# A change to a kernel

A Trainium2 kernel in raw Bass. Each change is traced through the code before it is run; then its result is given, and at the end why.

## The inputs

From the reference program:

~~~python
kernel_name = 'mk_xattn_seq_d1_seqx_r2_432b35'
~~~

The reference program's inputs, by name, type and shape:

~~~text
x: float32 [16, 256, 512]
ctx_1024: float32 [16, 256, 512]
fside_BxSx2_0: float32 [16, 256, 2]
fside_BxS2x2_0: float32 [16, 256, 2]
mask_BxS2_bf1: bool [16, 256]
L0_xattn_q_norm_g: float32 [512]
L0_xattn_q_norm_b: float32 [512]
L0_xattn_kv_norm_g: float32 [512]
L0_xattn_kv_norm_b: float32 [512]
L0_xattn_in_proj_w: float32 [1536, 512]
L0_xattn_in_proj_b: float32 [1536]
L0_xattn_out_proj_w: float32 [512, 512]
L0_xattn_out_proj_b: float32 [512]
L0_xattn_spatial_scale: float32 [16]
L0_xattn_spatial_offset: float32 [16]
L0_xattn_mlp_norm_g: float32 [512]
L0_xattn_mlp_norm_b: float32 [512]
L0_xattn_mlp_w1: float32 [2048, 512]
L0_xattn_mlp_b1: float32 [2048]
L0_xattn_mlp_w2: float32 [512, 2048]
L0_xattn_mlp_b2: float32 [512]
~~~

## The kernel

This version passes the check below.

~~~python
from contextlib import ExitStack
import concourse.bass as bass
from concourse import mybir
F32 = mybir.dt.float32
F32R = mybir.dt.float32r
BF16 = mybir.dt.bfloat16
F16 = mybir.dt.float16
U8 = mybir.dt.uint8
ALU = mybir.AluOpType
ACT = mybir.ActivationFunctionType
P = 128
LN_EPS = 1e-05
P_SCALE = 2.0 ** 14
HI, LO = 0, 1
PASSES = ((HI, HI), (HI, LO), (LO, HI))
V_SCALE = 2.0 ** 10
TINY = 1e-30
class Signal:
    def __init__(self, sem, step=1):
        self.sem, self.step, self.count = sem, step, 0
class Queue:
    def __init__(self):
        self.ops, self.seen = [], {}
    def wait(self, *marks):
        for mark in marks:
            if mark is None:
                continue
            signal, value = mark
            if self.seen.get(id(signal), 0) < value:
                self.seen[id(signal)] = value
                self.ops.append(lambda e, s=signal.sem, v=value: e.wait_ge(s, v))
    def do(self, make, signal=None):
        if signal is None:
            self.ops.append(make)
            return None
        signal.count += signal.step
        self.ops.append(lambda e, s=signal: make(e).then_inc(s.sem, s.step))
        return signal, signal.count
    def run(self, engine):
        for op in self.ops:
            op(engine)
def build_block(nc, x, ctx, tok_xy, q_xy, mask, w_qkv, w_o, w_1, w_2, cols, b_o, b_2, sp_scale, sp_offset, out, x1_dram):
    B, L, D = x.shape
    T = ctx.shape[1]
    H = sp_scale.shape[1]
    HD = D // H
    FF = w_1.shape[1]
    KT = D // P
    LC, TC = L // P, T // P
    HG, HPG = H // 4, 4
    MT = FF // P
    N_ITEMS = B * H
    GROUP_TOK = 512
    N_GROUPS = B * L // GROUP_TOK
    GT = GROUP_TOK // P
    SCORE_SCALE = float(HD) ** -0.5
    assert (L, T, D, HD, KT, HG) == (256, 256, 512, 32, 4, 4)
    es = ExitStack()
    with es:
        ARENA, ARENA_END = 16512, 229344
        at, top = {}, [ARENA]
        def sb(name, shape, dt, off=None):
            size = mybir.dt.size(dt)
            for n in shape[1:]:
                size *= n
            if off is None:
                off = top[0]
                top[0] += (size + 31) // 32 * 32
                assert top[0] <= ARENA_END, (name, top[0])
            at[name] = off
            return nc.alloc_sbuf_tensor_at(name, shape, dt, offset=off)
        ident = sb("ident", [P, P], F32)
        cols_sb = sb("cols", [P, cols.shape[1]], F32)
        scale_neg = sb("scale_neg", [P, H], F32)
        offset_sb = sb("offset", [P, H], F32)
        q_neg = sb("q_neg", [P, B * LC * 2], F32)
        gq = sb("gq", [P, KT], F32)
        bias_qkv = sb("bias_qkv", [P, 12], F32)
        neg_half = sb("neg_half", [P, 4], F32)
        stats = sb("stats", [P, 4, 6], F32)
        mean_var = sb("mean_var", [P, 4, 2], F32)
        var_eps = sb("var_eps", [P, 4], F32)
        rstd = sb("rstd", [P, 4], F32)
        b_o_sb = sb("b_o", [P, D], F32)
        SOFT_RING, PT_RING, STACK_RING, DIST_RING = 7, 6, 3, 4
        row_stats = sb("row_stats", [P, 3, SOFT_RING, LC], F32)
        neg_max, row_sum, row_inv = [row_stats[:, i, :, :] for i in range(3)]
        attn_y = sb("attn_y", [P, L], F32)
        x1_t = sb("x1_t", [P, D], F32)
        w_qkv_sb = sb("w_qkv_sb", [P, 2, KT, 3 * D], F32R)
        xT = sb("xT", [P, 2, 2, 2, KT, L], F32R)
        raw = sb("raw", [P, 4, D], F32)
        tok_rows = sb("tok_rows", [P, 2, T], F32)
        sq = sb("sq", [P, LC, T], F32)
        stack = sb("stack", [P, STACK_RING, HPG, 2, L], F32R)
        qk_parts = sb("qk_parts", [P, 3, 2, L], F32R)
        v_scale = sb("v_scale", [P, D], F32)
        soft = sb("soft", [P, SOFT_RING, LC, T], F32)
        pT = sb("pT", [P, PT_RING, 2, TC * L], F16)
        v_parts = sb("v_parts", [P, 2, TC, 2, D], F16)
        dist = sb("dist", [P, DIST_RING, LC, T], F32)
        attnT = sb("attnT", [P, 2, 2, HG, L], F32R)
        w_o_sb = sb("w_o_sb", [P, 2, KT, D], F32R)
        mask_u8 = sb("mask_u8", [P, T], U8)
        mask_row = sb("mask_row", [P, 2, T], F32)
        w_stage = [sb(f"w_stage{i}", [P, KT, D], F32, off) for i, off in enumerate((at["attnT"], at["attnT"] + KT * D * 4, at["pT"]))]
        w_v_square = sb("w_v_square", [P, KT, D], F32R, at["w_o_sb"])
        row_at = at["w_o_sb"] + KT * D * 4
        bias_row = [sb(f"bias_row{i}", [P, D], F32, off) for i, off in enumerate((row_at, row_at + D * 4, at["dist"] + 2 * LC * T * 4))]
        w_v_scaled = sb("w_v_scaled", [P, KT, D], F32, at["w_o_sb"])
        inv_row = sb("inv_row", [P, D], F32, row_at + 2 * D * 4)
        v_norm = sb("v_norm", [P, D], F32, at["pT"] + KT * D * 4)
        bias_w = sb("bias_w", [P, 3 * KT], F32)
        v_inv = sb("v_inv", [P, KT], F32)
        ones = sb("ones", [P, P], F32R)
        CHUNKS, CHUNK = MT // 4, 4
        chunk_bytes = 2 * KT * CHUNK * P * 4
        w_1_sb = [sb(f"w_1_{c}", [P, 2, KT, CHUNK * P], F32R, at["w_qkv_sb"] + c * chunk_bytes) for c in range(CHUNKS)]
        w_2_at = (at["stack"] + chunk_bytes // 2, at["soft"], at["soft"] + chunk_bytes, at["w_o_sb"])
        w_2_sb = [sb(f"w_2_{c}", [P, 2, CHUNK, D], F32R, off) for c, off in enumerate(w_2_at)]
        w_1_raw = [sb(f"w_1_raw{c}", [P, KT, CHUNK * P], F32, at[f"w_1_{c}"] + chunk_bytes // 2) for c in range(CHUNKS)]
        w_2_raw = [sb(f"w_2_raw{c}", [P, CHUNK, D], F32, off + chunk_bytes // 2) for c, off in enumerate(w_2_at)]
        hT = [sb(f"hT{g}", [P, 2, KT, GROUP_TOK], F32R, off)
              for g, off in enumerate((at["w_qkv_sb"] + CHUNKS * chunk_bytes, at["attnT"]))]
        x1_g = [sb(f"x1_g{g}", [P, GT, D], F32, off) for g, off in enumerate((at["raw"], at["soft"] + 2 * chunk_bytes))]
        x1_n = sb("x1_n", [P, 2, D], F32, at["tok_rows"])
        b_2_sb = sb("b_2", [P, D], F32, at["x1_g1"] + GT * D * 4)
        hid_bytes = 2 * GROUP_TOK * 4
        hid = [sb(f"hid{i}", [P, 2, GROUP_TOK], F32R, off)
               for i, off in enumerate((at["stack"], at["stack"] + hid_bytes, at["qk_parts"]))]
        gelu = sb("gelu", [P, 2, GROUP_TOK], F32, at["qk_parts"] + hid_bytes)
        assert at["w_1_0"] + CHUNKS * chunk_bytes + 2 * KT * GROUP_TOK * 4 <= at["raw"] and at["b_2"] + D * 4 <= at["attnT"]
        assert at["w_2_0"] + chunk_bytes <= at["qk_parts"] and at["gelu"] + 2 * GROUP_TOK * 4 <= at["soft"]
        def bank(name):
            return es.enter_context(nc.psum_tensor(name, [P, 512], F32))
        ps_s = [bank("ps_s0"), bank("ps_s1")]
        ps_pt = [bank("ps_pt0"), bank("ps_pt1")]
        ps_pv = bank("ps_pv")
        ps_tr = bank("ps_tr")
        ps_qk = bank("ps_qk")
        ps_vo = bank("ps_vo")
        def sig(name, step=1):
            return Signal(es.enter_context(nc.semaphore(name)), step)
        def dsig(name):
            return sig(name, 16)
        pe, act, dve, pool, sp = Queue(), Queue(), Queue(), Queue(), Queue()
        s_cols, s_small, s_bo = dsig("s_cols"), dsig("s_small"), dsig("s_bo")
        cols_in = sp.do(lambda e: e.dma_start(cols_sb[:], cols), s_cols)
        G_Q, B_Q, G_KV, B_KV, B_IN, G_M, B_M, B_1 = 0, 4, 8, 12, 16, 28, 32, 36
        s_id, s_cst = sig("s_id"), sig("s_cst")
        SMALL = ((scale_neg[:], sp_scale.to_broadcast([P, H])), (offset_sb[:], sp_offset.to_broadcast([P, H])), (q_neg[:], q_xy))
        pool.wait(pool.do(lambda e: e.memset(ident[:], 0.0), s_id))
        ident_done = pool.do(lambda e: e.affine_select(out=ident[:], in_=ident[:], compare_op=ALU.not_equal, fill=1.0,
                                                       base=0, pattern=[[-1, P]], channel_multiplier=1), s_id)
        pool.wait(ident_done)
        ones_done = pool.do(lambda e: e.memset(stack[96:97, :, :, 0, :].bitcast(F32), 1.0), s_id)
        pool.wait(ones_done)
        ones128_done = pool.do(lambda e: e.memset(ones[:].bitcast(F32), 1.0), s_id)
        half_done = pool.do(lambda e: e.memset(neg_half[:], -0.5), s_id)
        dve.wait(cols_in)
        gq_done = dve.do(lambda e: e.tensor_scalar(gq[:], cols_sb[:, G_Q:G_Q + KT], SCORE_SCALE, None, ALU.mult), s_cst)
        s_raw = [dsig(f"s_raw{i}") for i in range(4)]
        s_st, s_ag, s_ve, s_rs, s_ap = sig("s_st"), sig("s_ag"), sig("s_ve"), sig("s_rs"), sig("s_ap")
        s_xtr, s_xhi, s_xlo = sig("s_xtr"), sig("s_xhi"), sig("s_xlo")
        s_qk, s_qkhi, s_qklo = sig("s_qk"), sig("s_qkhi"), sig("s_qklo")
        s_stack = [dsig(f"s_stack{i}") for i in range(4)]
        s_v, s_vhi, s_vlo = sig("s_v"), sig("s_vhi"), sig("s_vlo")
        s_xy, s_sq, s_d2, s_dist = dsig("s_xy"), sig("s_sq"), sig("s_d2"), sig("s_dist")
        s_mu, s_mrow = dsig("s_mu"), sig("s_mrow")
        s_bias, s_score, s_max, s_exp, s_inv, s_norm = [sig(n) for n in ("s_bias", "s_score", "s_max", "s_exp", "s_inv", "s_norm")]
        s_t, s_pthi, s_ptlo, s_pv, s_y, s_ahi, s_alo = [sig(n) for n in ("s_t", "s_pthi", "s_ptlo", "s_pv", "s_y", "s_ahi", "s_alo")]
        s_o, s_res, s_x1 = sig("s_o"), dsig("s_res"), sig("s_x1")
        s_x1st = dsig("s_x1st")
        done = {}
        FIRST_USE = ("xlo_last", "qklo_last", "vo_free", "x1st_last", "gy_last")
        def got(*key):
            if key not in done and (key[0] in FIRST_USE or any(i < 0 for i in key[1:])):
                return None
            return done[key]
        CTX, X = 1, 0
        x_rows = x.rearrange("b (c p) d -> (b c) p d", p=P)
        c_rows = ctx.rearrange("b (c p) d -> (b c) p d", p=P)
        SEC_Q, SEC_K, SEC_V, SEC_O = range(4)
        STAGE = {SEC_Q: 1, SEC_K: 0, SEC_V: 2, SEC_O: 0}
        s_w = [dsig(f"s_w{sec}") for sec in range(4)]
        s_wsq, s_wv, s_vnorm2, s_vsc, s_vroot, s_vinv = sig("s_wsq"), sig("s_wv"), sig("s_vnorm2"), sig("s_vsc"), sig("s_vroot"), dsig("s_vinv")
        s_w_hi, s_w_lo = sig("s_w_hi"), sig("s_w_lo")
        s_brow, s_brow_sb, s_bcol = sig("s_brow"), sig("s_brow_sb"), sig("s_bcol")
        s_bcol_in = [dsig(f"s_bcol_in{sec}") for sec in range(3)]
        ps_brow = {SEC_Q: ps_s[0], SEC_K: ps_s[1], SEC_V: ps_pt[0]}
        def small_load():
            for dst, src in SMALL:
                done["small_in",] = sp.do(lambda e, d=dst, s=src: e.dma_start(d, s), s_small)
            done["bo",] = sp.do(lambda e: e.dma_start(b_o_sb[:], b_o.to_broadcast([P, D])), s_bo)
        def small_negate():
            dve.wait(got("small_in"))
            dve.do(lambda e: e.tensor_scalar(scale_neg[:], scale_neg[:], -1.0, None, ALU.mult), s_cst)
            done["small",] = dve.do(lambda e: e.tensor_scalar(q_neg[:], q_neg[:], -1.0, None, ALU.mult), s_cst)
        def weight_load(sec):
            src = w_o if sec == SEC_O else w_qkv[:, sec * D:(sec + 1) * D]
            sp.wait(*(got("wlo", SEC_K), got("brow", SEC_K)) if sec == SEC_O else ())
            done["win", sec] = sp.do(lambda e: e.dma_start(w_stage[STAGE[sec]][:], src.rearrange("(k p) n -> p k n", p=P)), s_w[sec])
        def weight_bias(sec):
            pe.wait(got("win", sec), cols_in)
            b_ln = B_Q if sec == SEC_Q else B_KV
            for k in range(KT):
                mm = lambda e, k=k: e.matmul(
                    ps_brow[sec][0:1, :], cols_sb[:, b_ln + k:b_ln + k + 1],
                    w_stage[STAGE[sec]][:, k, :].rearrange("p (m q) -> p q m", m=KT), start=(k == 0), stop=(k == KT - 1))
                done["brow", sec] = pe.do(mm, s_brow if k == KT - 1 else None)
        def bias_to_columns(sec):
            act.wait(got("brow", sec))
            row = bias_row[sec][0:1, :]
            copied = act.do(lambda e: e.activation(row, ps_brow[sec][0:1, :], ACT.Copy), s_brow_sb)
            sp.wait(copied)
            done["bcol_in", sec] = sp.do(lambda e: e.dma_start(bias_w[:, sec * KT:(sec + 1) * KT], row), s_bcol_in[sec])
        def bias_column(sec):
            part = slice(sec * KT, (sec + 1) * KT)
            dve.wait(got("bcol_in", sec))
            r = dve.do(lambda e: e.tensor_tensor(bias_qkv[:, part], bias_w[:, part], cols_sb[:, B_IN + sec * KT:B_IN + (sec + 1) * KT], ALU.add), s_bcol)
            if sec == SEC_Q:
                dve.wait(r)
                r = dve.do(lambda e: e.tensor_scalar(bias_qkv[:, part], bias_qkv[:, part], SCORE_SCALE, None, ALU.mult), s_bcol)
            done["bcol", sec] = r
        def weight_split(sec, k):
            raw_w = w_v_scaled[:, k, :] if sec == SEC_V else w_stage[STAGE[sec]][:, k, :]
            hi, lo = [w_o_sb[:, part, k, :] if sec == SEC_O else w_qkv_sb[:, part, k, sec * D:(sec + 1) * D] for part in (HI, LO)]
            g = {SEC_Q: gq[:, k:k + 1], SEC_K: cols_sb[:, G_KV + k:G_KV + k + 1]}.get(sec, 1.0)
            if sec == SEC_V:
                act.wait(got("wvs", k))
                dve.wait(got("wvs", k))
            act.wait(got("win", sec), gq_done, *(got(*key) for key in (
                ("wlo", SEC_V), ("bcol_in", SEC_K), ("bcol_in", SEC_Q), ("vinv",)) if sec == SEC_O))
            hi_done = act.do(lambda e: e.activation(hi, raw_w, ACT.Copy, scale=g), s_w_hi)
            dve.wait(hi_done)
            done["wlo", sec] = dve.do(lambda e: e.scalar_tensor_tensor(
                out=lo, in0=raw_w, scalar=g, in1=hi.bitcast(F32), op0=ALU.mult, op1=ALU.subtract), s_w_lo)
        def value_square(k):
            act.wait(got("win", SEC_V), cols_in)
            done["wsq", k] = act.do(lambda e: e.activation(
                w_v_square[:, k, :], w_stage[STAGE[SEC_V]][:, k, :], ACT.Square, scale=cols_sb[:, G_KV + k:G_KV + k + 1]), s_wsq)
        def value_norms():
            pe.wait(got("wsq", KT - 1), ones128_done)
            for k in range(KT):
                mm = lambda e, k=k: e.matmul(ps_pt[1][:], ones[:], w_v_square[:, k, :], start=(k == 0), stop=(k == KT - 1))
                done["vnorm2",] = pe.do(mm, s_vnorm2 if k == KT - 1 else None)
        def value_norm_floor():
            dve.wait(got("vnorm2"))
            done["vfloor",] = dve.do(lambda e: e.tensor_scalar(v_norm[:], ps_pt[1][:], TINY, V_SCALE ** -2, ALU.max, ALU.mult), s_vsc)
        def value_norm_root():
            act.wait(got("vfloor"))
            done["vroot",] = act.do(lambda e: e.activation(v_norm[:], v_norm[:], ACT.Sqrt), s_vroot)
        def value_scales():
            dve.wait(got("vroot"))
            done["vscale",] = dve.do(lambda e: e.reciprocal(v_scale[:], v_norm[:]), s_vsc)
            act.wait(got("vroot"))
            row = act.do(lambda e: e.activation(inv_row[0:1, :].rearrange("o (q m) -> o q m", m=KT),
                                                v_norm[0:1, :].rearrange("o (m q) -> o q m", m=KT), ACT.Copy, scale=1.0 / P_SCALE), s_vroot)
            sp.wait(row)
            done["vinv",] = sp.do(lambda e: e.dma_start(v_inv[:], inv_row[0:1, :]), s_vinv)
        def value_scale_weights(k):
            dve.wait(got("wsq", k), got("vnorm2"), got("vscale"))
            done["wvs", k] = dve.do(lambda e: e.scalar_tensor_tensor(
                out=w_v_scaled[:, k, :], in0=w_stage[STAGE[SEC_V]][:, k, :], scalar=cols_sb[:, G_KV + k:G_KV + k + 1],
                in1=v_scale[:], op0=ALU.mult, op1=ALU.mult), s_wv)
        def load_tile(b, i):
            src = (x_rows if i < 2 else c_rows)[b * 2 + i % 2]
            sp.wait(got("xtr", b - 1, i))
            done["raw", b, i] = sp.do(lambda e: e.dma_start(raw[:, i, :], src), s_raw[i])
        def load_coordinates(b):
            sp.wait(got("sq", b - 1))
            done["xy", b] = sp.do(lambda e: e.dma_start(tok_rows[:], tok_xy[b:b + 1].to_broadcast([P, 2, T])), s_xy)
        def load_mask(b):
            sp.wait(got("mrow_conv", b - 1))
            done["mask", b] = sp.do(lambda e: e.dma_start(mask_u8[96:97, :], mask[b:b + 1, :]), s_mu)
        def norm_stats(b, i):
            dve.wait(got("raw", b, i), got("ap", b - 1, i), got("rstd", b - 1, i // 2))
            st = dve.do(lambda e: e.bn_stats(stats[:, i, :], raw[:, i, :]), s_st)
            dve.wait(st)
            done["ag", b, i] = dve.do(lambda e: e.bn_aggr(mean_var[:, i, :], stats[:, i, :]), s_ag)
        def norm_eps(b, which):
            pair = slice(2 * which, 2 * which + 2)
            dve.wait(got("ag", b, 2 * which + 1), got("rstd", b - 1, which))
            done["ve", b, which] = dve.do(lambda e: e.tensor_scalar(
                var_eps[:, pair], mean_var[:, pair, 1], LN_EPS, None, ALU.add), s_ve)
        def norm_rstd(b, which):
            pair = slice(2 * which, 2 * which + 2)
            pool.wait(got("ve", b, which), half_done, got("ap", b - 1, 2 * which + 1))
            done["rstd", b, which] = pool.do(lambda e: e.tensor_tensor(rstd[:, pair], var_eps[:, pair], neg_half[:, pair], ALU.pow), s_rs)
        def norm_apply(b, i):
            dve.wait(got("rstd", b, i // 2))
            done["ap", b, i] = dve.do(lambda e: e.tensor_scalar(
                raw[:, i, :], raw[:, i, :], mean_var[:, i, 0:1], rstd[:, i:i + 1], ALU.subtract, ALU.mult), s_ap)
        def x_transpose(b, i):
            pe.wait(got("ap", b, i), got("xlo_last"), ident_done)
            for k in range(KT):
                tr = lambda e, i=i, k=k: e.transpose(ps_tr[:, k * P:(k + 1) * P], raw[:, i, k * P:(k + 1) * P], ident[:])
                last = pe.do(tr, s_xtr if k == KT - 1 else None)
            done["xtr", b, i] = last
        def x_parts(b, i):
            ring, which, tok = b % 2, i // 2, (i % 2) * P
            src = ps_tr[:].rearrange("p (k t) -> p k t", k=KT)
            hi = xT[:, ring, which, HI, :, tok:tok + P]
            lo = xT[:, ring, which, LO, :, tok:tok + P]
            act.wait(got("xtr", b, i), got("qk", 4 * (b - 2) + 3, 1), got("vproj", b - 2, 1))
            hi_done = act.do(lambda e, o=hi, s=src: e.activation(o, s, ACT.Copy), s_xhi)
            dve.wait(hi_done)
            done["xlo", b, i] = done["xlo_last",] = dve.do(lambda e, o=lo, s=src, h=hi: e.tensor_tensor(
                o, s, h.bitcast(F32), ALU.subtract), s_xlo)
        def qk_steps(G, which):
            b, hg = divmod(G, HG)
            ring = b % 2
            steps = []
            for k in range(KT):
                for wp, xp in PASSES:
                    first, last = (k, wp, xp) == (0, 0, 0), (k, wp, xp) == (KT - 1,) + PASSES[-1]
                    col = which * D + hg * P
                    mm = lambda e, k=k, wp=wp, xp=xp, f=first, l=last, c=col: e.matmul(
                        ps_qk[:, which * L:(which + 1) * L], w_qkv_sb[:, wp, k, c:c + P], xT[:, ring, which, xp, k, :], start=f, stop=l)
                    def step(mm=mm, f=first, l=last):
                        if f:
                            pe.wait(got("xlo", b, 2 * which + 1), got("qklo_last"), got("wlo", SEC_Q), got("wlo", SEC_K))
                        r = pe.do(mm, s_qk if l else None)
                        if l:
                            done["qk", G, which] = r
                    steps.append(step)
            return steps
        def qk_split(G):
            src, col, hi_of, lo_of = [], [], [], []
            for which in range(2):
                src.append(ps_qk[:, which * L:(which + 1) * L])
                col.append(bias_qkv[:, which * KT + G % HG:which * KT + G % HG + 1])
                his = slice(0, 2) if which else slice(1, 3)
                hi_of.append(qk_parts[:, his, which, :])
                lo_of.append(qk_parts[:, 2 if which else 0, which, :])
            act.wait(got("qk", G, 1), got("stack", G - 1), got("bcol", SEC_Q), got("bcol", SEC_K))
            for which in range(2):
                twice = src[which].rearrange("p (o l) -> p o l", o=1).to_broadcast([P, 2, L])
                hi_done = act.do(lambda e, o=hi_of[which], i=twice, c=col[which]: e.activation(o, i, ACT.Identity, bias=c), s_qkhi)
            dve.wait(hi_done)
            for which in range(2):
                done["qklo", G] = done["qklo_last",] = dve.do(
                    lambda e, o=lo_of[which], i=src[which], h=qk_parts[:, 1, which, :], c=col[which]: e.scalar_tensor_tensor(
                        out=o, in0=i, scalar=c, in1=h.bitcast(F32), op0=ALU.add, op1=ALU.subtract), s_qklo)
        def stack_copies(G):
            b, ring = G // HG, G % STACK_RING
            sp.wait(got("qklo", G), got("score", 4 * (G - STACK_RING) + 3), got("mrow", b), ones_done)
            for j in range(HPG):
                src = qk_parts[32 * j:32 * j + 32, :, :, :].bitcast(F32).rearrange("p r w l -> p r (w l)")
                dst = stack[0:96, ring, j, :, :].bitcast(F32).rearrange("p w l -> p (w l)")
                sp.do(lambda e, d=dst, s=src: e.dma_start(d, s), s_stack[ring])
            dst = stack[96:97, ring, :, 1, :].bitcast(F32)
            src = mask_row[96:97, b % 2, :].rearrange("p (o t) -> p o t", o=1).to_broadcast([1, HPG, T])
            done["stack", G] = sp.do(lambda e: e.dma_start(dst, src), s_stack[ring])
        def mask_steps(b):
            row, src = mask_row[96:97, b % 2, :], mask_u8[96:97, :]
            dve.wait(got("mask", b), got("stack", 4 * (b - 1) - 1))
            m1 = dve.do(lambda e: e.tensor_scalar(row, src, 0.0, -3.0e38, ALU.is_equal, ALU.mult), s_mrow)
            done["mrow_conv", b] = m1
            dve.wait(m1)
            done["mrow", b] = dve.do(lambda e: e.tensor_scalar(row, row, 3.0e38, None, ALU.mult), s_mrow)
        def v_steps(b, tt):
            ring = b % 2
            steps = []
            for k in range(KT):
                for xp, wp in PASSES:
                    first, last = (k, xp, wp) == (0, 0, 0), (k, xp, wp) == (KT - 1,) + PASSES[-1]
                    mm = lambda e, k=k, wp=wp, xp=xp, f=first, l=last: e.matmul(
                        ps_vo[:], xT[:, ring, 1, xp, k, tt * P:(tt + 1) * P], w_qkv_sb[:, wp, k, 2 * D:3 * D], start=f, stop=l)
                    def step(mm=mm, f=first, l=last):
                        if f:
                            pe.wait(got("xlo", b, 3), got("vo_free"), got("wlo", SEC_V))
                        r = pe.do(mm, s_v if l else None)
                        if l:
                            done["vproj", b, tt] = r
                    steps.append(step)
            return steps
        def v_split(b, tt):
            hi, lo = [v_parts[:, b % 2, tt, part, :] for part in (HI, LO)]
            act.wait(got("vproj", b, tt), got("pv", 4 * (b - 2) + 3))
            hi_done = act.do(lambda e: e.activation(hi, ps_vo[:], ACT.Copy), s_vhi)
            dve.wait(hi_done)
            done["v", b, tt] = done["vo_free",] = dve.do(lambda e: e.tensor_tensor(lo, ps_vo[:], hi, ALU.subtract), s_vlo)
        def dist_square(b, c):
            act.wait(got("xy", b), got("small"), got("d2", b - 1), got("bias", H * (b - DIST_RING + 1) - 1))
            if b == 2:
                act.wait(got("bcol_in", SEC_V))
            for lc in range(LC):
                dst = (dist[:, b % DIST_RING, lc, :], sq[:, lc, :])[c]
                col = (b * LC + lc) * 2 + c
                done["sq", b] = act.do(lambda e, o=dst, q=col: e.activation(o, tok_rows[:, c, :], ACT.Square, bias=q_neg[:, q:q + 1]), s_sq)
        def dist_sum(b):
            pool.wait(got("sq", b))
            d = dist[:, b % DIST_RING, :, :]
            done["d2", b] = pool.do(lambda e: e.tensor_tensor(d, d, sq[:], ALU.add), s_d2)
        def dist_floor(b):
            pool.wait(got("d2", b))
            d = dist[:, b % DIST_RING, :, :]
            done["d2max", b] = pool.do(lambda e: e.tensor_scalar(d, d, 0.0, None, ALU.max), s_d2)
        def dist_sqrt(b):
            if b % 2 == 0:
                act.wait(got("d2max", b + 1))
                d = dist[:, b % DIST_RING:b % DIST_RING + 2, :, :]
                done["dist", b] = done["dist", b + 1] = act.do(lambda e: e.activation(d, d, ACT.Sqrt), s_dist)
        def bias_tile(i):
            b, h = divmod(i, H)
            pool.wait(got("dist", b), got("t", i - SOFT_RING), got("small"))
            done["bias", i] = pool.do(lambda e: e.tensor_scalar(
                soft[:, i % SOFT_RING, :, :], dist[:, b % DIST_RING, :, :], scale_neg[:, h:h + 1], offset_sb[:, h:h + 1], ALU.mult, ALU.add), s_bias)
        def scores(i):
            b, h = divmod(i, H)
            ring, j = (i // 4) % STACK_RING, i % 4
            pe.wait(got("stack", i // 4), got("max", i - 2))
            for lc in range(LC):
                mm = lambda e, lc=lc: e.matmul(ps_s[i % 2][:, lc * T:(lc + 1) * T], stack[0:97, ring, j, 0, lc * P:(lc + 1) * P],
                                               stack[0:97, ring, j, 1, :], start=True, stop=True)
                r = pe.do(mm, s_score if lc == LC - 1 else None)
            done["score", i] = r
        def score_max(i):
            dve.wait(got("score", i), got("bias", i), got("exp", i - SOFT_RING))
            for lc in range(LC):
                done["max", i] = done["max", i, lc] = dve.do(lambda e, lc=lc: e.tensor_tensor_reduce(
                    soft[:, i % SOFT_RING, lc, :], ps_s[i % 2][:, lc * T:(lc + 1) * T], soft[:, i % SOFT_RING, lc, :], -1.0, 3.0e38,
                    ALU.add, ALU.min, neg_max[:, i % SOFT_RING, lc:lc + 1]), s_max)
        def exps(i):
            act.wait(got("inv", i - SOFT_RING))
            for lc in range(LC):
                act.wait(got("max", i, lc))
                done["exp", i] = act.do(lambda e, lc=lc: e.activation(
                    soft[:, i % SOFT_RING, lc, :], soft[:, i % SOFT_RING, lc, :], ACT.Exp, scale=-1.0, bias=neg_max[:, i % SOFT_RING, lc:lc + 1],
                    accum_out=row_sum[:, i % SOFT_RING, lc:lc + 1]), s_exp)
        def inverse(i):
            dve.wait(got("exp", i), got("norm", i - SOFT_RING))
            done["inv", i] = dve.do(lambda e: e.reciprocal(row_inv[:, i % SOFT_RING, :], row_sum[:, i % SOFT_RING, :]), s_inv)
        def normalise(i):
            pool.wait(got("inv", i))
            for lc in range(LC):
                done["norm", i] = pool.do(lambda e, lc=lc: e.tensor_scalar(
                    soft[:, i % SOFT_RING, lc, :], soft[:, i % SOFT_RING, lc, :], row_inv[:, i % SOFT_RING, lc:lc + 1], P_SCALE, ALU.mult, ALU.mult), s_norm)
        def p_transpose(i):
            pe.wait(got("norm", i), got("ptlo", i - 2))
            for tc in range(TC):
                for lc in range(LC):
                    tr = lambda e, tc=tc, lc=lc: e.transpose(
                        ps_pt[i % 2][:, tc * L + lc * P:tc * L + (lc + 1) * P], soft[:, i % SOFT_RING, lc, tc * P:(tc + 1) * P], ident[:])
                    r = pe.do(tr, s_t if (tc, lc) == (TC - 1, LC - 1) else None)
            done["t", i] = r
        def p_parts(i):
            hi, lo = pT[:, i % PT_RING, 0, :], pT[:, i % PT_RING, 1, :]
            act.wait(got("t", i), got("pv", (i - PT_RING) // 4) if i >= PT_RING else None)
            hi_done = act.do(lambda e: e.activation(hi, ps_pt[i % 2][:], ACT.Copy), s_pthi)
            dve.wait(hi_done)
            done["ptlo", i] = dve.do(lambda e: e.tensor_tensor(lo, ps_pt[i % 2][:], hi, ALU.subtract), s_ptlo)
        ROUNDS = [(tc, pp, vp) for tc in range(TC) for pp, vp in PASSES]
        def attend(G):
            b, hg = divmod(G, HG)
            pe.wait(got("ptlo", 4 * G + 3), got("v", b, 1), got("y", G - 1))
            for n, (tc, pp, vp) in enumerate(ROUNDS):
                for j in range(HPG):
                    h = hg * HPG + j
                    mm = lambda e, tc=tc, pp=pp, vp=vp, j=j, h=h, n=n: e.matmul(
                        ps_pv[32 * j:32 * j + 32, 0:L], v_parts[:, b % 2, tc, vp, h * HD:(h + 1) * HD],
                        pT[:, (4 * G + j) % PT_RING, pp, tc * L:(tc + 1) * L], start=(n == 0), stop=(n == len(ROUNDS) - 1))
                    r = pe.do(mm, s_pv if (n, j) == (len(ROUNDS) - 1, HPG - 1) else None)
            done["pv", G] = r
        def attn_scale(G):
            hg = G % HG
            dve.wait(got("pv", G), got("alo", G - 1), got("bcol", SEC_V), got("vinv"))
            done["y", G] = dve.do(lambda e: e.tensor_scalar(
                attn_y[:], ps_pv[:, 0:L], v_inv[:, hg:hg + 1], bias_qkv[:, 2 * KT + hg:2 * KT + hg + 1], ALU.mult, ALU.add), s_y)
        def attn_hi(G):
            b, hg = divmod(G, HG)
            act.wait(got("y", G), got("oproj", b - 2, 1))
            done["ahi", G] = act.do(lambda e: e.activation(attnT[:, b % 2, HI, hg, :], attn_y[:], ACT.Copy), s_ahi)
        def attn_lo(G):
            b, hg = divmod(G, HG)
            pool.wait(got("ahi", G))
            done["alo", G] = pool.do(lambda e: e.tensor_tensor(
                attnT[:, b % 2, LO, hg, :], attn_y[:], attnT[:, b % 2, HI, hg, :].bitcast(F32), ALU.subtract), s_alo)
        def o_steps(b, tt):
            steps = []
            for k in range(KT):
                for ap_, wp in PASSES:
                    first, last = (k, ap_, wp) == (0, 0, 0), (k, ap_, wp) == (KT - 1,) + PASSES[-1]
                    mm = lambda e, k=k, wp=wp, ap_=ap_, f=first, l=last: e.matmul(
                        ps_vo[:], attnT[:, b % 2, ap_, k, tt * P:(tt + 1) * P], w_o_sb[:, wp, k, :], start=f, stop=l)
                    def step(mm=mm, f=first, l=last):
                        if f:
                            pe.wait(got("alo", 4 * b + 3), got("vo_free"), got("wlo", SEC_O))
                        r = pe.do(mm, s_o if l else None)
                        if l:
                            done["oproj", b, tt] = r
                    steps.append(step)
            return steps
        def load_residual(b, tt):
            sp.wait(got("x1st_last"))
            done["res", b, tt] = sp.do(lambda e: e.dma_start(x1_t[:], x_rows[b * 2 + tt]), s_res)
        def add_residual(b, tt):
            dve.wait(got("oproj", b, tt), got("res", b, tt))
            r = done["vo_free",] = dve.do(lambda e: e.tensor_tensor(x1_t[:], ps_vo[:], x1_t[:], ALU.add), s_x1)
            sp.wait(r)
            done["x1st", b, tt] = done["x1st_last",] = sp.do(lambda e: e.dma_start(x1_dram[b * 2 + tt], x1_t[:]), s_x1st)
        s_w1, s_w2 = [dsig(f"s_w1_{c}") for c in range(CHUNKS)], [dsig(f"s_w2_{c}") for c in range(CHUNKS)]
        s_w1hi, s_w1lo, s_w2hi, s_w2lo, s_b2 = sig("s_w1hi"), sig("s_w1lo"), sig("s_w2hi"), sig("s_w2lo"), dsig("s_b2")
        s_g = [dsig(f"s_g{i}") for i in range(2 * GT)]
        s_gbo, s_gst, s_gag, s_gve, s_grs, s_gap = [sig(n) for n in ("s_gbo", "s_gst", "s_gag", "s_gve", "s_grs", "s_gap")]
        s_gtr, s_gy, s_ghi, s_glo = [sig(n) for n in ("s_gtr", "s_gy", "s_ghi", "s_glo")]
        s_m1, s_gelu, s_hhi, s_hlo, s_m2, s_xb, s_out = [sig(n) for n in ("s_m1", "s_gelu", "s_hhi", "s_hlo", "s_m2", "s_xb", "s_out")]
        s_st2 = [dsig(f"s_st2_{i}") for i in range(2 * GT)]
        ps_acc = [ps_s[0], ps_s[1], ps_pt[0], ps_pt[1]]
        ps_m1 = [ps_qk, ps_tr]
        out_rows = out.rearrange("b (c p) d -> (b c) p d", p=P)
        LAST_G, LAST_B, LAST_I = B * HG - 1, B - 1, B * H - 1
        def w1_load(c):
            sp.wait(got("qk", LAST_G, 1), got("vproj", LAST_B, 1))
            done["w1in", c] = sp.do(lambda e: e.dma_start(
                w_1_raw[c][:],
                w_1[:, c * CHUNK * P:(c + 1) * CHUNK * P].rearrange("(k p) n -> p k n", p=P)), s_w1[c])
        def w1_hi(c, k):
            act.wait(got("w1in", c))
            done["w1hi", c, k] = act.do(lambda e: e.activation(
                w_1_sb[c][:, HI, k, :], w_1_raw[c][:, k, :], ACT.Copy), s_w1hi)
        def w1_lo(c, k):
            dve.wait(got("w1hi", c, k))
            done["w1lo", c] = dve.do(lambda e: e.tensor_tensor(
                w_1_sb[c][:, LO, k, :], w_1_raw[c][:, k, :], w_1_sb[c][:, HI, k, :].bitcast(F32), ALU.subtract), s_w1lo)
        def w2_load(c):
            sp.wait(got(*(("score", LAST_I - HPG), ("pv", LAST_G), ("pv", LAST_G), ("oproj", LAST_B, 1))[c]))
            done["w2in", c] = sp.do(lambda e: e.dma_start(
                w_2_raw[c][:],
                w_2[c * CHUNK * P:(c + 1) * CHUNK * P, :].rearrange("(m p) n -> p m n", p=P)), s_w2[c])
        def w2_split(m):
            c, i = divmod(m, CHUNK)
            hi, lo = [w_2_sb[c][:, part, i, :] for part in (HI, LO)]
            raw_w = w_2_raw[c][:, i, :]
            act.wait(got("w2in", c))
            hi_done = act.do(lambda e: e.activation(hi, raw_w, ACT.Copy), s_w2hi)
            dve.wait(hi_done)
            done["w2lo", m] = dve.do(lambda e: e.tensor_tensor(lo, raw_w, hi.bitcast(F32), ALU.subtract), s_w2lo)
        def b2_load():
            sp.wait(got("bias", LAST_I))
            done["b2in",] = sp.do(lambda e: e.dma_start(b_2_sb[:], b_2.to_broadcast([P, D])), s_b2)
        def g_load(g):
            for i in range(GT):
                sp.wait(*[got("x1st", 2 * g + 1, tt) for tt in range(2)], got("gst", g - 2, i),
                        *(got("xtr", LAST_B, n) for n in range(4)) if g == 0 else (got("pv", LAST_G), got("bias", LAST_I)))
                done["gin", g, i] = sp.do(lambda e, i=i: e.dma_start(x1_g[g % 2][:, i, :], x1_dram[g * GT + i]), s_g[g % 2 * 4 + i])
        def g_bias(g, i):
            pool.wait(got("gin", g, i), got("bo"))
            tile = x1_g[g % 2][:, i, :]
            done["gbo", g, i] = pool.do(lambda e: e.tensor_tensor(tile, tile, b_o_sb[:], ALU.add), s_gbo)
        def g_stats(g, i):
            dve.wait(got("gbo", g, i), *(got("gap", g - 1, n) for n in range(GT)), *(got("ap", LAST_B, n) for n in range(4)))
            st = dve.do(lambda e: e.bn_stats(stats[:, i, :], x1_g[g % 2][:, i, :]), s_gst)
            dve.wait(st)
            done["gag", g] = dve.do(lambda e: e.bn_aggr(mean_var[:, i, :], stats[:, i, :]), s_gag)
        def g_eps(g):
            dve.wait(got("gag", g), got("rstd", LAST_B, CTX), got("rstd", LAST_B, X))
            done["gve", g] = dve.do(lambda e: e.tensor_scalar(var_eps[:], mean_var[:, :, 1], LN_EPS, None, ALU.add), s_gve)
        def g_rstd(g):
            pool.wait(got("gve", g))
            done["grs", g] = pool.do(lambda e: e.tensor_tensor(rstd[:], var_eps[:], neg_half[:], ALU.pow), s_grs)
        def g_apply(g, i):
            prev = (g, i - 2) if i >= 2 else (g - 1, i + 2)
            dve.wait(got("grs", g), got("glo", *prev), got("sq", LAST_B), got("d2", LAST_B))
            done["gap", g, i] = dve.do(lambda e: e.tensor_scalar(
                x1_n[:, i % 2, :], x1_g[g % 2][:, i, :], mean_var[:, i, 0:1], rstd[:, i:i + 1], ALU.subtract, ALU.mult), s_gap)
        def g_transpose(g, i):
            bank = ps_tr if g == 0 else ps_pv
            pe.wait(got("gap", g, i), got("gy_last"), got("xlo_last"), got("y", LAST_G) if g else None)
            for k in range(KT):
                tr = lambda e, k=k: e.transpose(bank[:, k * P:(k + 1) * P], x1_n[:, i % 2, k * P:(k + 1) * P], ident[:])
                done["gtr", g, i] = pe.do(tr, s_gtr if k == KT - 1 else None)
        def g_affine(g, i):
            bank = ps_tr if g == 0 else ps_pv
            dve.wait(got("gtr", g, i))
            for k in range(KT):
                done["gy", g, i] = done["gy_last",] = dve.do(lambda e, k=k: e.tensor_scalar(
                    x1_n[:, i % 2, k * P:(k + 1) * P], bank[:, k * P:(k + 1) * P],
                    cols_sb[:, G_M + k:G_M + k + 1], cols_sb[:, B_M + k:B_M + k + 1], ALU.mult, ALU.add), s_gy)
        def g_parts(g, i):
            src = x1_n[:, i % 2, :].rearrange("p (k t) -> p k t", k=KT)
            hi, lo = [hT[g % 2][:, part, :, i * P:(i + 1) * P] for part in (HI, LO)]
            act.wait(got("gy", g, i), got("m1", (g - 2) * MT + MT - 1),
                     *((got("qk", LAST_G, 1), got("vproj", LAST_B, 1)) if g == 0 else (got("oproj", LAST_B, 1),)))
            hi_done = act.do(lambda e: e.activation(hi, src, ACT.Copy), s_ghi)
            pool.wait(hi_done)
            done["glo", g, i] = pool.do(lambda e: e.tensor_tensor(lo, src, hi.bitcast(F32), ALU.subtract), s_glo)
        def g_bias2(g, i):
            pool.wait(got("gap", g, i), got("b2in"))
            tile = x1_g[g % 2][:, i, :]
            done["xb", g, i] = pool.do(lambda e: e.tensor_tensor(tile, tile, b_2_sb[:], ALU.add), s_xb)
        def mlp_up(s):
            g, m = divmod(s, MT)
            pe.wait(got("glo", g, GT - 1), got("w1lo", m // CHUNK), got("gelu", s - 2), got("qklo_last"), got("gy", 0, GT - 1))
            for k in range(KT):
                for wp, xp in PASSES:
                    first, last = (k, wp, xp) == (0, 0, 0), (k, wp, xp) == (KT - 1,) + PASSES[-1]
                    mm = lambda e, k=k, wp=wp, xp=xp, f=first, l=last: e.matmul(
                        ps_m1[s % 2][:], w_1_sb[m // CHUNK][:, wp, k, m % CHUNK * P:(m % CHUNK + 1) * P],
                        hT[g % 2][:, xp, k, :], start=f, stop=l)
                    done["m1", s] = pe.do(mm, s_m1 if last else None)
        def mlp_gelu(s):
            m = s % MT
            act.wait(got("m1", s), got("hlo", s - 2), got("score", LAST_I), got("stack", LAST_G))
            ge = done["gelu", s] = act.do(lambda e: e.activation(gelu[:, s % 2, :], ps_m1[s % 2][:], ACT.Gelu,
                                                                 bias=cols_sb[:, B_1 + m:B_1 + m + 1]), s_gelu)
            act.wait(ge, got("m2", s - 3))
            hh = act.do(lambda e: e.activation(hid[s % 3][:, HI, :], gelu[:, s % 2, :], ACT.Copy), s_hhi)
            dve.wait(hh)
            done["hlo", s] = dve.do(lambda e: e.tensor_tensor(
                hid[s % 3][:, LO, :], gelu[:, s % 2, :], hid[s % 3][:, HI, :].bitcast(F32), ALU.subtract), s_hlo)
        def mlp_down(s):
            g, m = divmod(s, MT)
            pe.wait(got("hlo", s), got("w2lo", m), got("max", LAST_I), got("ptlo", LAST_I))
            for i in range(GT):
                if m == 0:
                    pe.wait(got("out", g - 1, i))
                for hp, wp in PASSES:
                    mm = lambda e, i=i, hp=hp, wp=wp: e.matmul(
                        ps_acc[i][:], hid[s % 3][:, hp, i * P:(i + 1) * P], w_2_sb[m // CHUNK][:, wp, m % CHUNK, :],
                        start=(m == 0 and (hp, wp) == PASSES[0]), stop=(m == MT - 1 and (hp, wp) == PASSES[-1]))
                    done["m2", s] = pe.do(mm, s_m2 if (hp, wp) == PASSES[-1] else None)
                if m == MT - 1:
                    tile = x1_g[g % 2][:, i, :]
                    dve.wait(got("m2", s), got("xb", g, i))
                    done["out", g, i] = dve.do(lambda e, i=i, t=tile: e.tensor_tensor(t, ps_acc[i][:], t, ALU.add), s_out)
                    sp.wait(got("out", g, i))
                    done["gst", g, i] = sp.do(lambda e, i=i, t=tile: e.dma_start(out_rows[g * GT + i], t), s_st2[g % 2 * 4 + i])
        def mlp_side(s):
            g, m = divmod(s, MT)
            if g == 0:
                for c, first in ((2, 5), (3, 9)):
                    for k in (2 * (m - first), 2 * (m - first) + 1):
                        if 0 <= k < KT:
                            w1_hi(c, k)
                            w1_lo(c, k)
                if CHUNK < m:
                    w2_split(m - 1)
            if g == 1 and m == 0:
                w2_split(MT - 1)
            if 8 <= m < 12:
                g_bias2(g, m - 8)
            if g + 1 < N_GROUPS:
                if m == 4:
                    g_load(g + 1)
                if m in (6, 7):
                    g_bias(g + 1, 2 * (m - 6))
                    g_bias(g + 1, 2 * (m - 6) + 1)
                if m in (7, 8):
                    g_stats(g + 1, 2 * (m - 7))
                    g_stats(g + 1, 2 * (m - 7) + 1)
                if m == 9:
                    g_eps(g + 1)
                    g_rstd(g + 1)
                if m == 10:
                    g_apply(g + 1, 0)
                    g_apply(g + 1, 1)
                if 12 <= m < 14:
                    g_apply(g + 1, m - 10)
                if 11 <= m < 15:
                    g_transpose(g + 1, m - 11)
                    g_affine(g + 1, m - 11)
                    g_parts(g + 1, m - 11)
        def mlp_step(q):
            s, second = divmod(q, 2)
            if second:
                if 0 <= s - 2:
                    mlp_down(s - 2)
            elif s < N_GROUPS * MT:
                mlp_up(s)
                mlp_gelu(s)
                mlp_side(s)
        fill_vo, fill_qk = [], []
        ITEM, GROUP, BATCH = 1, HPG, H
        def v_fill(b, tt):
            fill_vo.extend(v_steps(b, tt))
        def fill(queue, n):
            for step in queue[:n]:
                step()
            del queue[:n]
        TILES = (2, 3, 0, 1)
        def tiles(first, step):
            return [(BATCH, first + 4 * n, lambda b, i=i: step(b, i)) for n, i in enumerate(TILES)]
        def halves(first, step, apart=4):
            return [(BATCH, first + apart * n, lambda b, n=n: step(b, n)) for n in range(2)]
        def v_halves(first, step):
            return [(BATCH, first + 4 * n, lambda b, n=n: step(b, n) if b else None) for n in range(2)]
        schedule = [
            (ITEM, -1, scores),
            (ITEM, 0, score_max),
            (ITEM, 2, inverse),
            (ITEM, 5, p_parts),
            (GROUP, -7, qk_split),
            (GROUP, -7, stack_copies),
            *v_halves(-10, v_split),
            *halves(30, add_residual),
            *tiles(-25, x_parts),
            (GROUP, 11, attn_scale),
            (ITEM, 1, exps),
            (GROUP, 12, attn_hi),
            *tiles(-36, norm_stats),
            (BATCH, -31, lambda b: norm_eps(b, CTX)),
            (BATCH, -30, lambda b: norm_rstd(b, CTX)),
            (BATCH, -23, lambda b: norm_eps(b, X)),
            (BATCH, -22, lambda b: norm_rstd(b, X)),
            *tiles(-28, norm_apply),
            *halves(-28, dist_square),
            (BATCH, -10, mask_steps),
            (BATCH, -22, dist_sum),
            (BATCH, -21, dist_floor),
            (BATCH, -2, dist_sqrt),
            (ITEM, 3, normalise),
            (ITEM, -1, bias_tile),
            (GROUP, 12, attn_lo),
            (ITEM, 4, p_transpose),
            (GROUP, 9, attend),
            (GROUP, -10, lambda G: fill_qk.extend(qk_steps(G, 0) + qk_steps(G, 1))),
            *v_halves(-13, v_fill),
            *halves(27, lambda b, tt: fill_vo.extend(o_steps(b, tt))),
            *tiles(-26, x_transpose),
            *tiles(-41, load_tile),
            (BATCH, -33, load_coordinates),
            (BATCH, -17, load_mask),
            (BATCH, 20, lambda b: load_residual(b, 0)),
            (BATCH, 30, lambda b: load_residual(b, 1)),
        ]
        QK_FILL, VO_FILL = (6, 0, 12, 6), (5, 2, 0, 5)
        single = {}
        def once(slot, step, *args):
            single.setdefault(slot, []).append((step, args))
        FIRST_SLOT = -41
        once(-29, weight_load, SEC_K)
        once(-28, weight_load, SEC_Q)
        once(-31, small_load)
        once(-27, weight_load, SEC_V)
        once(-12, weight_load, SEC_O)
        once(-29, small_negate)
        for slot, sec in ((-22, SEC_K), (-14, SEC_Q), (1, SEC_V)):
            once(slot, weight_bias, sec)
            once(max(slot + 1, -13), bias_to_columns, sec)
            once(max(slot + 6, -8), bias_column, sec)
        once(-16, value_norms)
        once(-15, value_norm_floor)
        once(-14, value_norm_root)
        once(-13, value_scales)
        for k in range(KT):
            once(-24 + k, weight_split, SEC_K, k)
            once(-20 + k, weight_split, SEC_Q, k)
            once(-20 + k, value_square, k)
            once(-10 + k, value_scale_weights, k)
            once(-9 + k, weight_split, SEC_V, k)
            once(-4 + k, weight_split, SEC_O, k)
        for tt in range(TC):
            for slot, step in ((-5, v_fill), (-2, v_split)):
                once(slot + 4 * tt, step, 0, tt)
        once(N_ITEMS - 28, g_load, 0)
        for i in range(GT):
            once(N_ITEMS - 24 + i, g_bias, 0, i)
            once(N_ITEMS - 23 + i, g_stats, 0, i)
        once(N_ITEMS - 19, g_eps, 0)
        once(N_ITEMS - 18, g_rstd, 0)
        for i in range(GT):
            once(N_ITEMS + (-17, -16, -9, -7)[i], g_apply, 0, i)
            once(N_ITEMS - 12 + 2 * i, g_transpose, 0, i)
            once(N_ITEMS - 11 + 2 * i, g_affine, 0, i)
            once(N_ITEMS - 10 + 2 * i, g_parts, 0, i)
        for c in range(CHUNKS):
            once(N_ITEMS - 11 + 2 * c, w1_load, c)
        for k in range(KT):
            for c in range(2):
                once(N_ITEMS - 7 + KT * c + k, w1_hi, c, k)
                once(N_ITEMS - 6 + KT * c + k, w1_lo, c, k)
        once(N_ITEMS - 4, w2_load, 0)
        for m in range(CHUNK):
            once(N_ITEMS + 1 + m, w2_split, m)
        once(N_ITEMS - 2, mlp_up, 0)
        once(N_ITEMS - 1, mlp_up, 1)
        once(N_ITEMS + 2, mlp_gelu, 0)
        once(N_ITEMS + 2, mlp_gelu, 1)
        once(N_ITEMS + 3, mlp_up, 2)
        once(N_ITEMS + 3, mlp_gelu, 2)
        once(N_ITEMS + 6, w2_load, 1)
        once(N_ITEMS + 6, w2_load, 2)
        once(N_ITEMS + 6, b2_load)
        once(N_ITEMS + 18, w2_load, 3)
        FIRST_MLP_SLOT, FIRST_MLP_STEP = 5, 5
        LAST_SLOT = N_ITEMS - H + 35
        for slot in range(FIRST_SLOT, LAST_SLOT):
            for every, first, step in schedule:
                k, rest = divmod(slot - first, every)
                if rest == 0 and 0 <= k < N_ITEMS // every:
                    step(k)
            for step, args in single.get(slot, ()):
                step(*args)
            fill(fill_qk, QK_FILL[slot % HPG])
            fill(fill_vo, VO_FILL[slot % HPG])
            if slot >= N_ITEMS + FIRST_MLP_SLOT:
                mlp_step(FIRST_MLP_STEP + slot - N_ITEMS - FIRST_MLP_SLOT)
        for q in range(FIRST_MLP_STEP + LAST_SLOT - N_ITEMS - FIRST_MLP_SLOT, 2 * (N_GROUPS * MT + 2)):
            mlp_step(q)
        for i in range(GT):
            for g in (N_GROUPS - 2, N_GROUPS - 1):
                sp.wait(got("gst", g, i))
        block = es.enter_context(nc.Block())
        block.sync(lambda e: sp.run(e))
        block.scalar(lambda e: act.run(e))
        block.vector(lambda e: dve.run(e))
        block.gpsimd(lambda e: pool.run(e))
        block.tensor(lambda e: pe.run(e))
def kernel(**inputs):
    import numpy as np
    import concourse.bacc as bacc
    from concourse.bass_utils import run_bass_kernel_spmd
    a = {k.replace("L0_xattn_", ""): np.asarray(v) for k, v in inputs.items()}
    x = a["x"]
    B, L, D = x.shape
    def columns(v):
        return v.reshape(-1, P).T
    lay = {
        "x": x,
        "ctx": a["ctx_1024"],
        "tok_xy": a["fside_BxS2x2_0"].transpose(0, 2, 1),
        "q_xy": a["fside_BxSx2_0"].reshape(-1, P, 2).transpose(1, 0, 2).reshape(P, -1),
        "mask": a["mask_BxS2_bf1"].view(np.uint8),
        "w_qkv": a["in_proj_w"].T,
        "w_o": a["out_proj_w"].T,
        "w_1": a["mlp_w1"].T,
        "w_2": a["mlp_w2"].T,
        "cols": np.concatenate([columns(a[n]) for n in (
            "q_norm_g", "q_norm_b", "kv_norm_g", "kv_norm_b", "in_proj_b", "mlp_norm_g", "mlp_norm_b", "mlp_b1")], axis=1),
        "b_o": a["out_proj_b"].reshape(1, -1),
        "b_2": a["mlp_b2"].reshape(1, -1),
        "sp_scale": a["spatial_scale"].reshape(1, -1),
        "sp_offset": a["spatial_offset"].reshape(1, -1),
    }
    nc = bacc.Bacc("TRN2", target_bir_lowering=False, num_devices=1)
    arrays, aps = {}, []
    for name, v in lay.items():
        arrays[f"in_{name}"] = np.ascontiguousarray(v)
        aps.append(nc.dram_tensor(f"in_{name}", v.shape, mybir.dt.from_np(v.dtype), kind="ExternalInput").ap())
    out = nc.dram_tensor("out_0", x.shape, F32, kind="ExternalOutput").ap()
    x1 = nc.dram_tensor("x1_scratch", (B * L // P, P, D), F32).ap()
    build_block(nc, *aps, out, x1)
    return run_bass_kernel_spmd(nc, [arrays], core_ids=[0]).results[0]["out_0"]
~~~

## The check

Each version is built for the chip and then run in the instruction-level simulator with its race detector on. The run must end, and the outputs must be finite and agree with the reference within bounds. A version can fail by a data race, a semaphore race, a deadlock, NaN or inf, wrong values, a read of memory that it has not written, or a refusal by the build. The simulator fills memory that was never written with NaN and refuses most reads of bytes that still belong to an earlier tile.

## Change 1, to the kernel above

~~~diff
--- before.py
+++ after.py
@@ -389,13 +389,13 @@
                 dst = (dist[:, b % DIST_RING, lc, :], sq[:, lc, :])[c]
                 col = (b * LC + lc) * 2 + c
                 done["sq", b] = act.do(lambda e, o=dst, q=col: e.activation(o, tok_rows[:, c, :], ACT.Square, bias=q_neg[:, q:q + 1]), s_sq)
-        def dist_sum(b):
+        def dist_sum(b, lc):
             pool.wait(got("sq", b))
-            d = dist[:, b % DIST_RING, :, :]
-            done["d2", b] = pool.do(lambda e: e.tensor_tensor(d, d, sq[:], ALU.add), s_d2)
-        def dist_floor(b):
-            pool.wait(got("d2", b))
-            d = dist[:, b % DIST_RING, :, :]
+            d = dist[:, b % DIST_RING, lc, :]
+            done["d2", b] = done["d2", b, lc] = pool.do(lambda e: e.tensor_tensor(d, d, sq[:, lc, :], ALU.add), s_d2)
+        def dist_floor(b, lc):
+            pool.wait(got("d2", b, lc))
+            d = dist[:, b % DIST_RING, lc, :]
             done["d2max", b] = pool.do(lambda e: e.tensor_scalar(d, d, 0.0, None, ALU.max), s_d2)
         def dist_sqrt(b):
             if b % 2 == 0:
@@ -701,18 +701,18 @@
             (GROUP, 12, attn_hi),
             *tiles(-36, norm_stats),
             (BATCH, -31, lambda b: norm_eps(b, CTX)),
-            (BATCH, -30, lambda b: norm_rstd(b, CTX)),
+            (BATCH, -29, lambda b: norm_rstd(b, CTX)),
             (BATCH, -23, lambda b: norm_eps(b, X)),
-            (BATCH, -22, lambda b: norm_rstd(b, X)),
+            (BATCH, -21, lambda b: norm_rstd(b, X)),
             *tiles(-28, norm_apply),
             *halves(-28, dist_square),
             (BATCH, -10, mask_steps),
-            (BATCH, -22, dist_sum),
-            (BATCH, -21, dist_floor),
+            *halves(-23, dist_sum, 2),
+            *halves(-20, dist_floor, 1),
             (BATCH, -2, dist_sqrt),
             (ITEM, 3, normalise),
             (ITEM, -1, bias_tile),
-            (GROUP, 12, attn_lo),
+            (GROUP, 13, attn_lo),
             (ITEM, 4, p_transpose),
             (GROUP, 9, attend),
             (GROUP, -10, lambda G: fill_qk.extend(qk_steps(G, 0) + qk_steps(G, 1))),
~~~

### Trace

1. The diff, hunk by hunk.
 - `dist_sum(b, lc)`: adds one `lc` half of `sq` into the same half of `dist`. It increments `s_d2` and records both `("d2", b)` and `("d2", b, lc)`.
 - `dist_floor(b, lc)`: waits for `("d2", b, lc)`, clamps one half, increments `s_d2`, and records `("d2max", b)`.
 - `norm_rstd` CTX moves from -30 to -29, and X from -22 to -21. Buffers are `var_eps`, `neg_half` and `rstd`; the semaphore is `s_rs`.
 - The `dist_sum` halves go to -23 and -21 (were one call at -22). The `dist_floor` halves go to -20 and -19 (were one call at -21).
 - `attn_lo` moves from 12 to 13. Buffers are `attn_y` and `attnT`; the semaphore is `s_alo`.

2. Operands of the halved ops. `dist[:, b % DIST_RING, lc, :]` and `sq[:, lc, :]` are both [128, 256] F32 in SBUF. GpSimd ran these ops on the wider view, and no PSUM is involved. `halves` builds `lambda b, n=n: step(b, n)`, so `lc` is 0 then 1. `d` and `lc` are locals of each call, so the later `make` lambdas hold the right half. Together the halves cover the 512 elements once.

3. Does each sum see all its squares? `dist_square` runs at 16b-28 (c=0, writes `dist`) and 16b-24 (c=1, writes `sq`). Each call loops over both `lc` and leaves `done["sq", b]` at its last increment. The sums at 16b-23 and 16b-21 therefore get the c=1, lc=1 mark, the fourth `s_sq` increment of the batch. ScalarE's queue is strict FIFO with all four increments on it, so that count covers both `dist` halves and both `sq` halves. For b=0 the slots are -28, -24, -23 and -21, all at or after -41.

4. `s_d2` values. Per batch the pool queue now makes sum 0, sum 1, floor 0, floor 1, that is 4b+1 to 4b+4. For b=0, floor 0 waits for 1 and floor 1 waits for 2. For b=3 the values are 13 to 16, with waits for 13 and 14. Each wait names the increment of the sum that wrote the same half, so the in-place floor follows its producer. The GpSimd warning that consecutive Pool instructions are no barrier between cores is met by an explicit wait, and each core also stays on its own partitions. One engine makes all increments in one queue, so no foreign increment can meet a count.

5. Could a reader of `("d2", b)` get only the first half's mark? There are two readers.
 - `dist_square(b)` asks for `got("d2", b - 1)` at 16b-28. The previous batch's sums were emitted at 16b-39 and 16b-37, so the key holds the lc=1 mark, 4(b-1)+2. That protects both halves of `sq` before c=1 overwrites them.
 - `g_apply(0, 0)` at N_ITEMS-17 asks for `("d2", LAST_B)`. The last batch's second sum is at N_ITEMS-16-21 = N_ITEMS-37, so the mark is again final. This matters because `x1_n` (4096 bytes at `tok_rows`) overlays `tok_rows` and `sq` exactly, 2048 bytes each.

6. Could `dist_sqrt` run before the later floor? For even b it is emitted at 16b-2 and waits for `("d2max", b + 1)`. Floors of b+1 are at 16(b+1)-20 = 16b-4 and 16b-3. Both precede 16b-2 in emission, so the key exists and holds floor 1's mark. For b=0 the floors of batch 1 sit at -4 and -3, and the square root is at -2, waiting for `s_d2` = 8. That count also covers batch 0's floors at -20 and -19. A middle pair, b=4, has floors of 5 at 60 and 61 and the root at 62. The margin is one slot and it is sufficient; `bias_tile(16b)` follows at 16b-1 and waits for `("dist", b)`.

7. Reuse of a `dist` ring slot. `dist_square(b)` waits for `("bias", H * (b - 3) - 1)`, the last bias tile of batch b-4. That tile waited for the root, which waited for the floors, so the halved pool writes are ordered before the new square. For ring 2, `bias_row[SEC_V]` shares its 2048 bytes; the `b == 2` wait for `bcol_in` still precedes the squares, and the sums come after those.

8. `norm_rstd` later. CTX: `norm_eps` at -31, `norm_rstd` at -29, `norm_apply(b, 2)` at -28. X: -23, -21, and `norm_apply(b, 0)` at -20. The producer stays ahead of the reader in both. Next batch: `norm_stats(b, 2)` at 16b-36 wants `("rstd", b-1, 1)` from 16b-45, and `norm_stats(b, 0)` at 16b-28 wants `("rstd", b-1, 0)` from 16b-37. `norm_rstd`'s own wait, `("ap", b-1, 2 * which + 1)`, was emitted at 16b-40 for CTX and 16b-32 for X. The tail's `g_eps` at N_ITEMS-19 finds the last X rstd from N_ITEMS-37. All keys exist.

9. `attn_lo` one slot later. `attn_scale(G + 1)` is at 4G+15 and waits for `("alo", G)` from 4G+13, so `attn_y` is not overwritten while pool reads it; `attn_lo` itself waits for `ahi`, so ScalarE's read of `attn_y` is covered too. `o_steps(b, 0)` is queued at 16b+27 and its first step asks for `("alo", 4b+3)`, emitted at 4(4b+3)+13 = 16b+25. The last group lands at N_ITEMS-4+13 = N_ITEMS+9, below `LAST_SLOT` = N_ITEMS+19, so no call is dropped. The `attnT` LO slice stays guarded by `attn_hi`'s wait for `oproj` of b-2, which `attn_lo` inherits through `ahi`.

10. Can the changed pool order deadlock? `got` returns only marks already emitted, and every queue runs in emission order, so each wait points to an earlier emission. The one list is a valid order for all engines, and no cycle can form. A missing key would raise `KeyError` at build, but steps 5, 6, 8 and 9 found every moved reader after its writer.

11. Weighing. No fault was found. The riskiest access is the joint square root over two `dist` rings, now one slot after the last half-floor; `act.wait(got("d2max", b + 1))` closes it because floor 1 at 16b-3 is already recorded. The other delicate place is `sq` reuse, closed by `got("d2", b - 1)` naming the second half. Arithmetic per element is unchanged. The forecast is a pass.

Verdict before the run: it passes the check (chance of passing: 96 in 100).

### Result

The version passed the check.

## Why change 1 passed

A near version failed with a data race:

~~~text
RaceCondition: Single-core race (core 0)
READ(dist_76) without proper synchronization with prior op WRITE(dist_76) which is Pool instruction #22, but this READ is only synchronized with Pool instructions through #21.
Prior Instruction I-8965 :  PL TensorScalarPtr wait:S[s_d2]>=6 out=[dt.float32@dist_76_set+768:[[2048, 128], [1, 256]]] in=[dt.float32@dist_76_set+768:[[2048, 128], [1, 256]], 0] op0=AluOpType.max reverse0=False op1=AluOpType.bypass reverse1=False apply_transpose=False is_tensor_scalar_addr=False is_scalar_tensor_tensor=False is_tensor_tensor_scan=False negate_second_output=False  update:S[s_d2]++1
[cut]
~~~

From that version to this one:

~~~diff
--- before.py
+++ after.py
@@ -702,16 +702,16 @@
             *tiles(-36, norm_stats),
             (BATCH, -31, lambda b: norm_eps(b, CTX)),
-            (BATCH, -30, lambda b: norm_rstd(b, CTX)),
+            (BATCH, -29, lambda b: norm_rstd(b, CTX)),
             (BATCH, -23, lambda b: norm_eps(b, X)),
-            (BATCH, -22, lambda b: norm_rstd(b, X)),
+            (BATCH, -21, lambda b: norm_rstd(b, X)),
             *tiles(-28, norm_apply),
             *halves(-28, dist_square),
             (BATCH, -10, mask_steps),
             *halves(-23, dist_sum, 2),
-            *halves(-19, dist_floor, 2),
+            *halves(-20, dist_floor, 1),
             (BATCH, -2, dist_sqrt),
             (ITEM, 3, normalise),
             (ITEM, -1, bias_tile),
-            (GROUP, 12, attn_lo),
+            (GROUP, 13, attn_lo),
             (ITEM, 4, p_transpose),
             (GROUP, 9, attend),
~~~

The change splits one floor per batch into two, yet `("d2max", b)` is overwritten by each half, and only the last value covers both. `dist_sqrt` reads both halves of two ring slots in one activation, at slot 16b-2, behind `act.wait(got("d2max", b + 1))`. `got` returns the mark recorded so far in the emission loop, so the wait is complete only if floor 1 of batch b+1 is emitted before the root. `*halves(-20, dist_floor, 1)` puts those floors at 16b-4 and 16b-3, both ahead. For b=0 the mark is `s_d2` = 8.

The near version has `*halves(-19, dist_floor, 2)`, giving 16b-3 and 16b-1. The root at 16b-2 then finds only floor 0's mark, 7 for b=0. The message fits: the unordered write waits for `S[s_d2]>=6`, batch 1's second sum, and lands at element 768 = 512 + 256, ring slot 1, half 1; the read is ordered only through #21. The message does not print the reader; `dist_sqrt(0)` is the likely one. The rule, that a reused key holds only its latest emitted mark, comes from the code. The retimed `norm_rstd` and `attn_lo` lines also differ but do not touch `dist`. Chip behaviour: not run.

The trace in hindsight. Step 6 decided it: floors at 16b-4 and 16b-3, root at 16b-2, with `s_d2` = 8 for the first pair. It asked the question that the near version's run answers. Recounted, step 4's 4b+1 to 4b+4, step 5's 16b-39 and 16b-37, and step 9's 16b+25 against 16b+27 all hold. No step rested on left-out lines. The result bears out, in the simulator, the orderings that the moved `norm_rstd` and `attn_lo` lines rely on.

To carry over. When one producer is split into parts that record the same completion key, check that the last part is emitted before the code looks that key up for a reader of all parts; an early lookup finds a valid but partial mark and raises no error.
